# A change to a kernel

A Trainium2 kernel in raw Bass. Each change is traced through the code before it is run; then its result is given, and at the end why.

## The inputs

From the reference program:

~~~python
kernel_name = 'mk_recurrent_d1_jaxref_r4_19575c'
_drawn_inputs = setup_inputs
def setup_inputs(seed: int=0):
    np.random.seed(seed)
    _w = jnp.asarray
    def _L0_attn_setup():
        import jax, jax.numpy as jnp
        import numpy as np
        def soft_clamp(x, lo, hi, sharpness):
            c = (hi + lo) / 2.0
            r = (hi - lo) / 2.0
            xn = (x - c) / (r + 1e-08)
            return jnp.tanh(xn * sharpness) / sharpness * r + c
        key = jax.random.key(seed)
        ks = jax.random.split(key, 7)
        B, L, D, N = (2, 512, 256, 16)
        x = jax.random.normal(ks[0], (B, L, D), dtype=jnp.float32)
        Wdt = jax.random.normal(ks[1], (D, D), dtype=jnp.float32) * 0.02
        bdt = jnp.full((D,), -2.0, dtype=jnp.float32)
        WB = jax.random.normal(ks[2], (N, D), dtype=jnp.float32) * (1.0 / np.sqrt(D))
        WC = jax.random.normal(ks[3], (N, D), dtype=jnp.float32) * (1.0 / np.sqrt(D))
        A_log = jax.random.normal(ks[4], (D, N), dtype=jnp.float32) * 0.1
        Dp = jnp.full((D,), 0.1, dtype=jnp.float32)
        return {'x': x, 'Wdt': Wdt, 'bdt': bdt, 'WB': WB, 'WC': WC, 'A_log': A_log, 'Dp': Dp}
    _L0_attn_in = _L0_attn_setup()
    def _L0_ffn_setup():
        import jax, jax.numpy as jnp
        import numpy as np
        import math
        N_EXP = 8
        TOP_K = 2
        CAPACITY_FACTOR = 1.25
        def _capacity(num_tokens):
            cap = math.floor(TOP_K * CAPACITY_FACTOR * num_tokens / N_EXP)
            cap += cap % 2
            return int(cap)
        key = jax.random.key(seed)
        k1, k2, k3, k4 = jax.random.split(key, 4)
        B, C, d = (4, 256, 256)
        x = jax.random.normal(k1, (B, C, d), dtype=jnp.float32)
        w_g = jax.random.normal(k2, (d, N_EXP), dtype=jnp.float32) * 0.02
        c_fc = jax.random.normal(k3, (N_EXP, d, 4 * d), dtype=jnp.float32) * 0.02
        c_proj = jax.random.normal(k4, (N_EXP, 4 * d, d), dtype=jnp.float32) * 0.02
        return {'x': x, 'w_g': w_g, 'c_fc': c_fc, 'c_proj': c_proj}
    _L0_ffn_in = _L0_ffn_setup()
    _d = {'L0_attn_x': _L0_attn_in['x'], 'L0_attn_Wdt': _L0_attn_in['Wdt'], 'L0_attn_bdt': _L0_attn_in['bdt'], 'L0_attn_WB': _L0_attn_in['WB'], 'L0_attn_WC': _L0_attn_in['WC'], 'L0_attn_A_log': _L0_attn_in['A_log'], 'L0_attn_Dp': _L0_attn_in['Dp'], 'L0_ffn_w_g': _L0_ffn_in['w_g'], 'L0_ffn_c_fc': _L0_ffn_in['c_fc'], 'L0_ffn_c_proj': _L0_ffn_in['c_proj']}
    _x0 = _d['L0_attn_x']
    _d['L0_attn_x'] = jax.random.normal(jax.random.fold_in(jax.random.key(seed), 1), (4, 1024, 256), dtype=_x0.dtype)
    del _x0
    return _d
def setup_inputs(seed=0):
    import zlib
    import numpy as np
    out = dict(_drawn_inputs(seed))
    spreads = {'L0_attn_bdt': (-2.0, 0.6), 'L0_attn_Dp': (0.10000000149011612, 0.6)}
    factors = {'L0_attn_Wdt': 8.0, 'L0_attn_A_log': 8.0}
    for name, (base, spread) in spreads.items():
        noise = np.random.default_rng([zlib.crc32(name.encode()), seed]).standard_normal(out[name].shape)
        drawn = base * np.exp(spread * noise) if base else spread * noise
        out[name] = jnp.asarray(drawn.astype(out[name].dtype))
    for name, factor in factors.items():
        out[name] = (out[name] * factor).astype(out[name].dtype)
    return out
~~~

## The kernel

This version passes the check below. Parts that the changes do not touch are left out, as marked.

~~~python
from contextlib import ExitStack
import concourse.bass as bass
from concourse import mybir
NB, NT, D, NS = 4, 1024, 256, 16
NE, CAP, FF = 8, 1280, 1024
P = 128
DH = D // P
TOK = NB * NT
TILES = TOK // P
CH = NT // P
HALF = 64
NHALF = NT // HALF
BLK = 16
NBLK = NT // BLK
BPB = P // BLK
QUAD = 4
QPB = BLK // QUAD
RING = 2 * BLK
# ... lines 19 to 27 stand in the diff
DT_LO, DT_HI, SHARP = 0.001, 0.1, 0.5
DT_C, DT_R = (DT_HI + DT_LO) / 2, (DT_HI - DT_LO) / 2
# ... lines 30 to 36 stand in the diff
    ctx = ExitStack()
    with ctx:
        def sb(name, shape, dt=f32):
# ... lines 40 to 47 stand in the diff
        ident = sb("ident", [P, P])
        ones = sb("ones", [P, P])
        bsum = sb("bsum", [P, P])
        winmask = sb("winmask", [P, 8])
        zeros = sb("zeros", [P, 2 * D])
# ... lines 53 to 55 left out
        a16 = sb("a16", [P, DH * NS])
        be = sb("be", [P, NT, 2])
        ccol = sb("ccol", [P, BLK + NT])
# ... lines 59 to 66 stand in the diff
        def take(n):
            at[0] += n
            assert at[0] <= ARENA, at[0]
            return arena[:, at[0] - n:at[0]]
        SD = NB * DH * HALF
        tanhb = take(2 * P * HALF).rearrange("p (f s t) -> p f s t", f=2, t=HALF)
        stage = take(2 * 2 * SD).rearrange("p (f w s) -> p f w s", f=2, w=2)
        da = take(RING * P).rearrange("p (t d) -> p t d", d=P)
        ur = take(RING * P).rearrange("p (t d) -> p t d", d=P)
        hr = take(RING * P).rearrange("p (t d) -> p t d", d=P)
        win = take(BLK * NG * WIN).rearrange("p (t c g) -> p t c g", g=NG, c=WIN)
        xt = take(DH * TS).rearrange("p (k s) -> p k s", k=DH)
# ... lines 79 to 86 stand in the diff
        vv = take(P)
        junk = take(2 * P).rearrange("p (f d) -> p f d", f=2)
# ... lines 89 to 96 left out
        at2 = [0]
        def lay(n):
            at2[0] += n
            assert at2[0] <= ARENA, at2[0]
            return arena[:, at2[0] - n:at2[0]]
        xnat = lay(TILES * D).rearrange("p (b i d) -> p b i d", b=NB, i=CH)
        xnT = lay(CH * DH * NB * P).rearrange("p (i k b t) -> p i k b t", i=CH, k=DH, b=NB)
        spl = lay(CH * DH * NB * P).rearrange("p (i k m) -> p i k m", i=CH, k=DH)
# ... lines 105 to 111 stand in the diff
        wdt_sb = lay(DH * D).rearrange("p (k m) -> p k m", k=DH)
        wb_sb = lay(DH * 32).rearrange("p (k m) -> p k m", k=DH)
        wc_sb = lay(DH * 32).rearrange("p (k m) -> p k m", k=DH)
# ... lines 115 to 119 left out
        JT = TILES
# ... lines 121 to 130 left out
        keepm = lay(NE * 2 * JT).rearrange("p (e k j) -> p e k j", e=NE, k=2)
        lows = lay(P)
        top = lay(2 * JT).rearrange("p (k j) -> p k j", k=2)
# ... lines 134 to 145 stand in the diff
            assert at3[0] <= ARENA, at3[0]
            return arena[:, at3[0] - n:at3[0]]
        GR = 4
        xl = end(2 * GR * D).rearrange("p (f g d) -> p f g d", f=2, g=GR)
        yl = end(2 * GR * D).rearrange("p (f g d) -> p f g d", f=2, g=GR)
        g0 = end(2 * GR * D).rearrange("p (f g d) -> p f g d", f=2, g=GR)
        g1 = end(2 * GR * D).rearrange("p (f g d) -> p f g d", f=2, g=GR)
# ... lines 153 to 155 left out
        ps = [ctx.enter_context(nc.psum_tensor(f"ps{i}", [P, 512], f32)) for i in range(8)]
        ld_x = [sem(f"ld_x{k}") for k in range(CH)]
        ld_w = sem("ld_w")
        ld_v = sem("ld_v")
        memz = sem("memz")
        padz = sem("padz")
# ... lines 162 to 165 left out
        xn_ready = sem("xn_ready")
# ... lines 167 to 172 left out
        sp_ready = sem("sp_ready")
# ... lines 174 to 184 left out
        dxn_ready = sem("dxn_ready")
        dx_done = [sem(f"dx_done{k}") for k in range(2)]
        lg_ps = sem("lg_ps")
        rt_in = sem("rt_in")
# ... lines 189 to 191 left out
        gap_exp = sem("gap_exp")
        route_ready = sem("route_ready")
# ... lines 194 to 200 stand in the diff
        h_ready = sem("h_ready")
        q_ready = sem("q_ready")
# ... lines 203 to 206 left out
        ta_ps = sem("ta_ps")
# ... lines 208 to 211 left out
        tanh_done = sem("tanh_done")
        stage_in = sem("stage_in")
# ... lines 214 to 219 left out
        decay_ready = sem("decay_ready")
        y_out = sem("y_out")
        dx_in = sem("dx_in")
        xrow_in = sem("xrow_in")
        xt_tp = sem("xt_tp")
        xt_in = sem("xt_in")
        mm1_ps = sem("mm1_ps")
        gelu_done = sem("gelu_done")
        mm2_ps = sem("mm2_ps")
        ye_sb = sem("ye_sb")
        ye_out = sem("ye_out")
        wf_in = sem("wf_in")
        wp_in = sem("wp_in")
        fin_x = [sem(f"fin_x{k}") for k in range(2)]
        fin_y = [sem(f"fin_y{k}") for k in range(2)]
        fin_g = [sem(f"fin_g{k}") for k in range(2)]
        f_half = sem("f_half")
        f_ready = sem("f_ready")
# ... lines 238 to 246 left out
        for i in range(TPE):
            work += [("up", i, j, 4) for j in range(FC // 2)] + [("turn", i, 0, 1)] + [("down", i, c, 8) for c in range(2)]
        total = sum(w[3] for w in work)
        by_quad, n = [[] for _ in range(P // QUAD)], 0
# ... lines 251 to 256 stand in the diff
            for i in range(CH):
                sp.dma_start(xnat[:, :, i, :], xn_tok[:, :, i, :]).then_inc(ld_x[i], 16)
            sp.dma_start(wdt_sb, wdtT.rearrange("(k p) m -> p k m", p=P)).then_inc(ld_w, 16)
            sp.dma_start(wb_sb, wb.rearrange("(k p) m -> p k m", p=P)).then_inc(ld_w, 16)
            sp.dma_start(wc_sb, wc.rearrange("(k p) m -> p k m", p=P)).then_inc(ld_w, 16)
            sp.dma_start(wg_sb, w_g.rearrange("(k p) m -> p k m", p=P)).then_inc(ld_w, 16)
# ... lines 263 to 274 stand in the diff
                sp.wait_ge(fst_ready, i + 1)
                for h in range(2):
                    sp.dma_start(feed[2 * i + h, :, 0, :].rearrange("p (g t) -> p g t", t=HALF),
                                 dtc[:, i % 2].rearrange("p (g h t) -> p h g t", h=2, t=HALF)[:, h]).then_inc(fst_done[i % 2], 16)
                sp.dma_start(feed[2 * i:2 * i + 2, :, 1, :].rearrange("h p s -> p h s"),
                             dxc[:, i % 2].rearrange("p (h s) -> p h s", h=2)).then_inc(fst_done[i % 2], 16)
            sp.dma_start(feed[NHALF, :, 0, :], dtc[:, 1, 0:SD]).then_inc(fst_done[0], 16)
            sp.dma_start(feed[NHALF, :, 1, :], dxc[:, 1, 0:SD]).then_inc(fst_done[0], 16)
            sp.wait_ge(fst_done[0], 48 * CH // 2 + 32)
            sp.wait_ge(fst_done[1], 48 * CH // 2)
# ... lines 285 to 317 stand in the diff
                        sp.wait_ge(tanh_done, m * 2 + f + 1)
# ... lines 319 to 329 stand in the diff
            sp.wait_ge(decay_ready, NHALF + 1)
            sp.wait_ge(ta_ps, NT // QUAD + 1)
            sp.wait_ge(y_out, 16 * (NBLK + 2) + 1)
            for i in range(CH):
                if i >= 2:
# ... lines 335 to 340 stand in the diff
            sp.wait_ge(o_ready, CH)
# ... lines 342 to 349 stand in the diff
            n = [0]
            def made(ins):
                n[0] += 1
                ins.then_inc(consts, 1)
            g.memset(zeros[:, :], 0.0).then_inc(memz, 1)
# ... lines 355 to 360 left out
            made(g.memset(dtbias[:, :], -DT_C * SHARP / (DT_R + 1e-8)))
            made(g.memset(lows, 1.0))
# ... lines 363 to 369 stand in the diff
            pk = pick[:, :, :].rearrange("p t (g n) -> p t g n", g=NG)
            made(g.affine_select(out=pk, in_=pk, compare_op=ALU.not_equal, fill=1.0, base=0,
                                 pattern=[[-NG, BLK], [-1, NG], [0, NS]], channel_multiplier=1))
            q4 = bsum[:, :].rearrange("p (b c) -> p b c", b=NB)
            made(g.affine_select(out=q4, in_=q4, compare_op=ALU.is_ge, fill=0.0, base=0,
                                 pattern=[[-32, NB], [0, 32]], channel_multiplier=1))
# ... lines 376 to 387 left out
            for i in range(CH + 3):
# ... lines 389 to 391 left out
                if i >= 3:
# ... lines 393 to 414 stand in the diff
                pool.wait_ge(m_ready, count)
                g.tensor_tensor(sv[:, slot, 1:2], mx, neghalf[:, 0:1], ALU.pow).then_inc(s_ready, 1)
            def windows(half, ccols, count, blk):
                pool.wait_ge(s_ready, count)
                g.tensor_tensor(cs, ccols, sv[:, half * BLK:(half + 1) * BLK, 1], ALU.mult).then_inc(cs_ready, 1)
                pool.wait_ge(cs_ready, blk)
# ... lines 421 to 445 stand in the diff
            links = [0]
# ... lines 447 to 488 left out
            v.tensor_scalar(a16[:, :], alog, -1.0 / 16.0, None, ALU.mult).then_inc(a_ready, 1)
            hops = [0]
            def hop(ins):
                hops[0] += 1
                ins.then_inc(rt_chain, 1)
# ... lines 494 to 500 stand in the diff
                hop(v.tensor_reduce(out=top[:, k, :], in_=cur.rearrange("p e j -> p j e"), axis=AX.X, op=ALU.max))
                hop(v.tensor_tensor(tmp, cur, top[:, k, :].unsqueeze(1).broadcast_to([P, NE, JT]), ALU.is_equal))
# ... lines 503 to 517 left out
            hop(v.tensor_tensor(inc, inc, tot, ALU.subtract))
            hop(v.tensor_tensor(inc, inc, ps[7][:, :].rearrange("p (e k j) -> p e k j", e=NE, k=2), ALU.add))
# ... lines 520 to 534 stand in the diff
                v.tensor_copy(dsb, ps[5][:, P:2 * P]).then_inc(e_chain, 1)
                dve.wait_ge(e_chain, i + 1)
                v.scalar_tensor_tensor(be[:, cols, 1], ps[5][:, 0:P], 1.0 / CLAMP ** 2, dsb, ALU.mult, ALU.mult).then_inc(e_used, 1)
            dve.wait_ge(bc_sb, CH)
            for i in range(CH):
# ... lines 540 to 547 left out
                v.tensor_tensor(dxc[:, i % 2].rearrange("p (t b k) -> p k b t", b=NB, k=DH),
                                dtc[:, i % 2].rearrange("p (k b t) -> p k b t", k=DH, b=NB), xnT[:, i], ALU.mult).then_inc(fst_ready, 1)
# ... lines 550 to 556 stand in the diff
            dve.wait_ge(loop_go, 5)
            for s_, c_ in ((T_ready, BLK), (v_ready, BLK), (ac_ready, BLK), (m_ready, BLK), (h_ready, BLK), (q_ready, BLK)):
                dve.sem_inc(s_, c_)
# ... lines 560 to 595 left out
            def last_product(i):
# ... lines 597 to 600 left out
                v.tensor_tensor(sl[:, f], sl[:, f], yl[:, f], ALU.mult).then_inc(f_mul, 1)
                dve.wait_ge(f_mul, i + 1)
                if i >= 2:
                    dve.wait_ge(o_out[f], 16 * (i // 2))
# ... lines 605 to 611 stand in the diff
                    v.tensor_scalar(fm[:, f, b, :], g0[:, f, b, :], wsel[:, 0, b * CH + i:b * CH + i + 1], None,
                                    ALU.mult).then_inc(f_half, 1)
                for b in range(NB):
                    dve.wait_ge(f_half, NB * i + b + 1)
                    v.scalar_tensor_tensor(fm[:, f, b, :], g1[:, f, b, :], wsel[:, 1, b * CH + i:b * CH + i + 1],
                                           fm[:, f, b, :], ALU.mult, ALU.add).then_inc(f_ready, 1)
# ... lines 618 to 621 left out
        def _(act):
# ... lines 623 to 629 left out
            act.wait_ge(consts, CONSTS)
            a.activation(alog, alog, ACT.Tanh, scale=0.1).then_inc(a_tanh, 1)
# ... lines 632 to 637 stand in the diff
                    last = a.activation(xnT[:, i, k].rearrange("p b t -> p (b t)"), ps[TURN_BANKS[i % 2][k]][:, :], ACT.Copy)
                last.then_inc(xt_sb, 1)
            turned(0)
            for i in range(CH):
# ... lines 642 to 646 left out
                for k in range(DH):
                    a.activation(rel[:, i % 2, k, :], ps[2 + k][:, :], ACT.Relu, bias=bdt_sb[:, k:k + 1])
                    last = a.activation(spl[:, i, k, :], ps[2 + k][:, :], ACT.Abs, bias=bdt_sb[:, k:k + 1])
                last.then_inc(z_used, 1)
                act.wait_ge(z_used, i + 1)
                link(a.activation(spl[:, i], spl[:, i], ACT.Exp, scale=-1.0))
                a.activation(spl[:, i], spl[:, i], ACT.Ln, bias=1.0).then_inc(sp_half, 1)
# ... lines 654 to 659 stand in the diff
                if i + 2 < CH:
                    soft_clamp(i + 2)
                if i == 0:
# ... lines 663 to 672 stand in the diff
            act.sem_inc(da_done, 2)
# ... lines 674 to 702 stand in the diff
                a.activation(ysb, ps[3][:, 0:P], ACT.Copy).then_inc(y_sb, 1)
            with act.Fori(0, CH) as m:
                for g in range(BPB):
# ... lines 706 to 709 left out
                    for q in range(QPB):
# ... lines 711 to 724 left out
                        for kind, i, j, _ in by_quad[g * QPB + q]:
                            if kind == "up":
                                if j == 0:
                                    act.wait_ge(mm2_ps, m * (TPE * 2) + (i * 2 + 1))
                                act.wait_ge(mm1_ps, m * (TPE * FC // 2) + (i * FC // 2 + j + 2))
                                a.activation(hid[:, 2 * j:2 * j + 2, :].rearrange("p c s -> p (c s)"), ps[4 + j % 2][:, :],
                                             ACT.Gelu).then_inc(gelu_done, 1)
                            elif kind == "turn":
                                act.wait_ge(xt_tp, m * TPE + (i + 2))
# ... lines 734 to 740 stand in the diff
                        if g % 4 == 0 and q == 0:
                            act.wait_ge(stage_in, m * 32 + (16 * (f + 2)))
                            act.wait_ge(ta_ps, m * (P // QUAD) + (f * (HALF // QUAD) + 1))
                        last = tanh_ops(1 - f, 2 * (QPB * (g % 4) + q), 2)
# ... lines 745 to 757 left out
        def _(pe):
# ... lines 759 to 770 left out
            for i in range(CH):
# ... lines 772 to 789 left out
                for b in range(NB):
                    j = b * CH + i
                    for k in range(DH):
                        last = t.matmul(ps[6][:, j * NE:(j + 1) * NE], xnT[:, i, k, b, :], wg_sb[:, k, :],
                                        start=k == 0, stop=k == DH - 1)
                if i == CH - 1:
                    last.then_inc(lg_ps, 1)
            pe.wait_ge(rt_in, 1)
# ... lines 798 to 803 stand in the diff
                    pe.wait_ge(e_used, i)
                for b in range(NB):
                    for k in range(DH):
                        t.matmul(ps[5][32 * b:32 * b + 32, 0:P], ones[:, 0:32], sq[:, k, b * P:(b + 1) * P],
# ... lines 808 to 813 stand in the diff
            pe.sem_inc(mm1_ps, 1)
            pe.sem_inc(mm2_ps, 1)
            pe.sem_inc(y_done, 1)
            pe.sem_inc(ta_ps, 1)
            def turn_rows(n):
                for k in range(DH):
# ... lines 820 to 832 stand in the diff
                pe.wait_ge(dx_in, (n + 1) * 16)
                t.matmul(ps[3][:, 0:P], ident[:, :], dxt, start=True, stop=False)
                for j in range(BLK):
                    last = t.matmul(ps[3][:, 0:P], win[:, j, BLK - 1 - j:2 * BLK - 1 - j, :].rearrange("p c g -> p (c g)"), hr[:, half * BLK + j, :],
# ... lines 837 to 839 left out
            with pe.Fori(0, CH) as m:
                for g in range(BPB):
# ... lines 842 to 845 left out
                    for q in range(QPB):
# ... lines 847 to 858 left out
                        for kind, i, j, _ in by_quad[g * QPB + q]:
                            if kind == "up":
# ... lines 861 to 864 left out
                                pe.wait_ge(gelu_done, m * (TPE * FC // 2) + (i * FC // 2 + j + 1))
                                for c in range(2):
                                    for k in range(DH):
                                        last = t.matmul(ps[4 + j % 2][:, c * TS:(c + 1) * TS],
                                                        wf[:, k, (2 * j + c) * P:(2 * j + c + 1) * P], xt[:, k, :],
# ... lines 870 to 876 stand in the diff
                                    if i == 0:
                                        pe.wait_ge(wp_in, m * 16 + 16)
                                    pe.wait_ge(gelu_done, m * (TPE * FC // 2) + ((i + 1) * FC // 2 + 2))
                                    pe.wait_ge(ye_sb, m * TPE + (i + 1))
                                for k in range(FC):
                                    last = t.matmul(ps[7][:, j * D:(j + 1) * D], hid[:, k, j * P:(j + 1) * P], wp[:, k, :],
# ... lines 883 to 923 left out
~~~

## The check

Each version is built for the chip and then run in the instruction-level simulator with its race detector on. The run must end, and the outputs must be finite and agree with the reference within bounds. A version can fail by a data race, a semaphore race, a deadlock, NaN or inf, wrong values, a read of memory that it has not written, or a refusal by the build. The simulator fills memory that was never written with NaN and refuses most reads of bytes that still belong to an earlier tile.

## Change 1, to the kernel above

~~~diff
--- before.py
+++ after.py
@@ -19,9 +19,8 @@
 SLOTS = NE * CAP
 TS = 256
 TPE = CAP // TS
-PADROWS = 2 * TS
-TRASH = SLOTS + PADROWS
-XE_ROWS = TRASH + 2 * TOK
+SC = SLOTS // P
+EC = CAP // P
 YPAD = 2 * BLK
 FC = FF // P
 CLAMP = 20.0
@@ -30,7 +29,7 @@
 WIN = 2 * BLK - 1
 NG = NB * DH
 TURN_BANKS = ((0, 1), (5, 7))
-CONSTS = 20
+CONSTS = 22
 def build(nc, x, wdtT, bdt, wb, wc, a_log, dpar, w_g, c_fc, c_proj, out):
     f32, bf16, i32 = mybir.dt.float32, mybir.dt.bfloat16, mybir.dt.int32
     ALU, ACT, AX = mybir.AluOpType, mybir.ActivationFunctionType, mybir.AxisListType
@@ -40,8 +39,8 @@
             return ctx.enter_context(nc.sbuf_tensor(name, shape, dt))
         def sem(name):
             return ctx.enter_context(nc.semaphore(name))
-        xe = nc.dram_tensor("xe", (XE_ROWS, D), f32, kind="Internal").ap()
-        ye = nc.dram_tensor("ye", (SLOTS, D), f32, kind="Internal").ap()
+        xnd = nc.dram_tensor("xnd", (TOK + P, D), f32, kind="Internal").ap()
+        moe = nc.dram_tensor("moe", (2 * TOK + P, D), f32, kind="Internal").ap()
         feed = nc.dram_tensor("feed", (NHALF + 1, P, 2, NB * DH * HALF), f32, kind="Internal").ap()
         dx = nc.dram_tensor("dx", (NT + YPAD, NB, D), f32, kind="Internal").ap()
         ys = nc.dram_tensor("ys", (NT + YPAD, NB, D), f32, kind="Internal").ap()
@@ -59,8 +58,10 @@
         mv = sb("mv", [P, TILES, 2])
         rstd = sb("rstd", [P, TILES])
         wsel = sb("wsel", [P, 2, TILES])
-        src_i = sb("src_i", [P, 2, TILES], i32)
-        dst_i = sb("dst_i", [P, 2, TILES], i32)
+        slot_src = sb("slot_src", [P, SC + EC], i32)
+        slot_dst = sb("slot_dst", [P, SC], i32)
+        src_now = sb("src_now", [P, EC], i32)
+        dst_now = sb("dst_now", [P, EC], i32)
         ARENA = 40704
         arena = sb("arena", [P, ARENA])
         at = [0]
@@ -79,8 +80,8 @@
         hid = take(FC * TS).rearrange("p (k s) -> p k s", k=FC)
         xrow = take(2 * D).rearrange("p (c d) -> p c d", c=2)
         yrow = take(2 * D).rearrange("p (c d) -> p c d", c=2)
-        wf = sb("wf", [P, DH, FF])
-        wp = sb("wp", [P, FC, D])
+        wf = sb("wf", [P, DH, FF])[:, :, :]
+        wp = sb("wp", [P, FC, D])[:, :, :]
         ysb = take(P)
         xin = take(P)
         dxt = take(P)
@@ -105,7 +106,7 @@
         rel = lay(2 * DH * NB * P).rearrange("p (f k m) -> p f k m", f=2, k=DH)
         dtc = lay(2 * 2 * SD).rearrange("p (f s) -> p f s", f=2)
         dxc = lay(2 * 2 * SD).rearrange("p (f s) -> p f s", f=2)
-        sq = lay(DH * NB * P).rearrange("p (k m) -> p k m", k=DH)
+        sq = rel[:, 0]
         sqb = lay(P)
         dsb = lay(P)
         dxn = lay(2 * NB * D).rearrange("p (f b d) -> p f b d", f=2, b=NB)
@@ -134,12 +135,25 @@
         eix = lay(2 * JT).rearrange("p (k j) -> p k j", k=2)
         rank = lay(2 * JT).rearrange("p (k j) -> p k j", k=2)
         keep = lay(2 * JT).rearrange("p (k j) -> p k j", k=2)
-        row = lay(2 * JT).rearrange("p (k j) -> p k j", k=2)
-        trash = lay(2 * JT).rearrange("p (k j) -> p k j", k=2)
-        trash_i = lay(2 * JT).bitcast(i32).rearrange("p (k j) -> p k j", k=2)
+        lo = lay(2 * JT).rearrange("p (k j) -> p k j", k=2)
+        hi = lay(2 * JT).rearrange("p (k j) -> p k j", k=2)
+        rank_i = lay(2 * JT).bitcast(i32).rearrange("p (k j) -> p k j", k=2)
+        lo_i = lay(2 * JT).bitcast(i32).rearrange("p (k j) -> p k j", k=2)
+        hi_i = lay(2 * JT).bitcast(i32).rearrange("p (k j) -> p k j", k=2)
+        rowid = lay(2 * JT).rearrange("p (k j) -> p k j", k=2)
+        rowid_i = lay(2 * JT).bitcast(i32).rearrange("p (k j) -> p k j", k=2)
+        cols_i = lay(P).bitcast(i32)
+        cols = lay(P)
+        pcol = lay(1)
+        acc = lay(SC)
+        free = lay(SC)
+        dt0 = lay(SD)
+        lohot = wp.rearrange("p k d -> p (k d)").rearrange("p (f n c) -> p f n c", f=2, n=8)
+        wflat = wf.rearrange("p k d -> p (k d)")
+        hihot = wflat[:, 0:8 * SC].rearrange("p (n c) -> p n c", n=8)
+        hirow = wflat[:, 8 * SC:24 * SC].rearrange("p (f n c) -> p f n c", f=2, n=8)
         pw = lay(4 * JT).rearrange("p (k j) -> p k j", k=4)
         alog = lay(DH * NS)
-        prologue_words = at2[0]
         at3 = [0]
         def end(n):
             at3[0] += n
@@ -194,7 +208,14 @@
         a_tanh = sem("a_tanh")
         a_exp = sem("a_exp")
         a_ready = sem("a_ready")
-        scat_done = sem("scat_done")
+        xn_out = sem("xn_out")
+        lo_ready = sem("lo_ready")
+        hi_half = sem("hi_half")
+        hi_ready = sem("hi_ready")
+        hot_used = sem("hot_used")
+        slots_ready = sem("slots_ready")
+        dt0_ready = sem("dt0_ready")
+        rows_staged = sem("rows_staged")
         loop_go = sem("loop_go")
         init_win = sem("init_win")
         T_ready = sem("T_ready")
@@ -251,6 +272,16 @@
         for w in work:
             by_quad[min(P // QUAD - 1, (n + w[3] // 2) * (P // QUAD) // total)].append(w)
             n += w[3]
+        at_step = {}
+        for qd, items in enumerate(by_quad):
+            for kind, i, j, _ in items:
+                if kind == "turn" or (kind == "down" and j == 1):
+                    for c in range(2):
+                        k = qd * QUAD - BLK + 2 * QUAD
+                        while k in at_step:
+                            k += 1
+                        at_step[k] = (kind, i, c)
+        assert min(at_step) >= 0 and max(at_step) < P, at_step
         block = ctx.enter_context(nc.Block())
         @block.sync
         def _(sp):
@@ -263,12 +294,9 @@
             sp.dma_start(bdt_sb, bdt.rearrange("(k p) -> p k", p=P), allow_slow_non_contiguous=True).then_inc(ld_v, 16)
             sp.dma_start(alog.rearrange("p (k n) -> p k n", k=DH), a_log.rearrange("(k p) n -> p k n", p=P)).then_inc(ld_v, 16)
             sp.dma_start(dpb, dpar.rearrange("(a d) -> a d", a=1).broadcast_to([P, D])).then_inc(ld_v, 16)
-            sp.wait_ge(memz, 1)
-            sp.dma_start(xe[0:TRASH, :].rearrange("(r p) d -> p r d", p=P),
-                         zeros[:, 0:D].unsqueeze(1).broadcast_to([P, TRASH // P, D])).then_inc(padz, 16)
-            for b in range(NB):
-                sp.dma_start(dx[0:YPAD, b, :], zeros[0:YPAD, 0:D]).then_inc(padz, 16)
-            for i in range(CH):
+            for i in range(CH):
+                sp.wait_ge(xn_ready, i + 1)
+                sp.dma_start(xnd[0:TOK, :].rearrange("(b i p) d -> p b i d", p=P, i=CH)[:, :, i, :], xnat[:, :, i, :]).then_inc(xn_out, 16)
                 sp.wait_ge(dxn_ready, i + 1)
                 sp.dma_start(dx_tok[:, i], dxn[:, i % 2]).then_inc(dx_done[i % 2], 16)
             for i in range(CH):
@@ -285,33 +313,21 @@
             for k in range(2):
                 sp.wait_ge(dx_done[k], 16 * CH // 2)
             sp.sem_inc(loop_go, 1)
+            sp.wait_ge(padz, 16 * (NB + 3))
             sp.wait_ge(loop_go, 5)
             sp.sem_inc(y_out, 1)
-            sp.sem_inc(ye_out, 1)
             sp.dma_start(stage[:, 0, :, :], feed[0]).then_inc(stage_in, 16)
-            sp.dma_start(xrow, xe[0:TS, :].rearrange("(c p) d -> p c d", p=P)).then_inc(xrow_in, 16)
-            sp.wait_ge(xt_tp, 1)
-            sp.dma_start(xrow, xe[TS:2 * TS, :].rearrange("(c p) d -> p c d", p=P)).then_inc(xrow_in, 16)
             def load_dx(n, at):
                 sp.wait_ge(y_done, n + 1)
                 sp.dma_start(dxt, dx[at, :, :].rearrange("t b (k d) -> (t b k) d", k=DH)).then_inc(dx_in, 16)
             def store_y(n, at):
                 sp.wait_ge(y_sb, n + 1)
                 sp.dma_start(ys[at, :, :].rearrange("t b (k d) -> (t b k) d", k=DH), ysb).then_inc(y_out, 16)
-            def experts_rows(m, kind, i, j):
-                if kind == "turn":
-                    sp.wait_ge(xt_tp, m * TPE + i + 2)
-                    sp.dma_start(xrow, xe[bass.ds(m * CAP + (i + 2) * TS, TS), :]
-                                 .rearrange("(c p) d -> p c d", p=P)).then_inc(xrow_in, 16)
-                if kind == "down" and j == 1:
-                    sp.wait_ge(ye_sb, m * TPE + i + 2)
-                    sp.dma_start(ye[bass.ds(m * CAP + i * TS, TS), :]
-                                 .rearrange("(c p) d -> p c d", p=P), yrow).then_inc(ye_out, 16)
             with sp.Fori(0, CH) as m:
                 sp.wait_ge(mm1_ps, m * (TPE * FC // 2) + 1)
-                sp.dma_start(wf[:, :, :], c_fc[bass.ds(m, 1), :, :].rearrange("e (k p) f -> p (e k) f", p=P)).then_inc(wf_in, 16)
+                sp.dma_start(wf, c_fc[bass.ds(m, 1), :, :].rearrange("e (k p) f -> p (e k) f", p=P)).then_inc(wf_in, 16)
                 sp.wait_ge(mm2_ps, m * (TPE * 2) + 1)
-                sp.dma_start(wp[:, :, :], c_proj[bass.ds(m, 1), :, :].rearrange("e (k p) d -> p (e k) d", p=P)).then_inc(wp_in, 16)
+                sp.dma_start(wp, c_proj[bass.ds(m, 1), :, :].rearrange("e (k p) d -> p (e k) d", p=P)).then_inc(wp_in, 16)
                 for g in range(BPB):
                     if g % 4 == 0:
                         f = g // 4
@@ -319,11 +335,7 @@
                         sp.dma_start(stage[:, 1 - f, :, :].rearrange("p w s -> p (w s)"),
                                      feed[bass.ds(m * 2 + f + 1, 1), :, :, :].rearrange("h p w s -> p (h w s)")).then_inc(stage_in, 16)
                     load_dx(m * BPB + g, bass.ds(m * P + g * BLK, BLK))
-                    for kind, i, j, _ in sum(by_quad[g * QPB:g * QPB + 2], []):
-                        experts_rows(m, kind, i, j)
                     store_y(m * BPB + g, bass.ds(m * P + g * BLK, BLK))
-                    for kind, i, j, _ in sum(by_quad[g * QPB + 2:(g + 1) * QPB], []):
-                        experts_rows(m, kind, i, j)
             for n in range(NBLK, NBLK + 2):
                 load_dx(n, slice(n * BLK, (n + 1) * BLK))
                 store_y(n, slice(n * BLK, (n + 1) * BLK))
@@ -335,6 +347,11 @@
                     sp.wait_ge(o_ready, i - 1)
                 sp.dma_start(xl[:, i % 2], xn_tok[:, :, i, :]).then_inc(fin_x[i % 2], 16)
                 sp.dma_start(yl[:, i % 2], ys_tok[:, i]).then_inc(fin_y[i % 2], 16)
+                if i == 0:
+                    sp.wait_ge(ye_out, 32 * NE * TPE + 1)
+                for k, to in enumerate((g0, g1)):
+                    sp.dma_start(to[:, i % 2], moe[k * TOK:(k + 1) * TOK, :].rearrange("(b i p) d -> p b i d", p=P, i=CH)[:, :, i, :])\
+                        .then_inc(fin_g[i % 2], 16)
                 if i >= 1:
                     sp.wait_ge(o_ready, i)
                     sp.dma_start(out_tok[:, :, i - 1, :], ol[:, (i - 1) % 2]).then_inc(o_out[(i - 1) % 2], 16)
@@ -342,8 +359,7 @@
             sp.dma_start(out_tok[:, :, CH - 1, :], ol[:, (CH - 1) % 2]).then_inc(o_out[(CH - 1) % 2], 16)
             for k in range(2):
                 sp.wait_ge(o_out[k], 16 * CH // 2)
-            sp.wait_ge(padz, 16 * (NB + 1))
-            sp.wait_ge(ye_out, 16 * NE * TPE + 1)
+            sp.wait_ge(xn_out, 16 * CH)
         @block.gpsimd
         def _(pool):
             g = nc.gpsimd
@@ -363,7 +379,9 @@
             made(g.memset(keepm, 1.0))
             made(g.memset(ccol[:, 0:BLK], 0.0))
             made(g.iota(iom_i, pattern=[[1, NE], [0, JT]], base=-NE, channel_multiplier=0))
-            made(g.iota(trash_i, pattern=[[TOK, 2], [P, JT]], base=TRASH, channel_multiplier=1))
+            made(g.iota(rowid_i, pattern=[[TOK, 2], [P, JT]], base=-2 * TOK, channel_multiplier=1))
+            made(g.iota(cols_i, pattern=[[1, P]], base=0, channel_multiplier=0))
+            made(g.memset(slot_src[:, SC:], 0))
             pool.wait_ge(consts, n[0])
             made(g.affine_select(out=ident[:, :], in_=ident[:, :], compare_op=ALU.not_equal, fill=1.0, base=0,
                                  pattern=[[-1, P]], channel_multiplier=1))
@@ -393,22 +411,35 @@
                     c = i - 3
                     pool.wait_ge(sp_half, c + 1)
                     g.tensor_tensor(spl[:, c], spl[:, c], rel[:, c % 2], ALU.add).then_inc(sp_ready, 1)
-            pool.wait_ge(padz, 16 * (NB + 1))
-            pool.wait_ge(route_ready, 1)
-            pool.wait_ge(xn_ready, CH)
-            for b in range(NB):
-                for i in range(CH):
-                    for k in range(2):
-                        g.indirect_dma_start(
-                            out=xe, out_offset=bass.IndirectOffsetOnAxis(ap=dst_i[:, k, b * CH + i:b * CH + i + 1], axis=0),
-                            in_=xnat[:, b, i, :], in_offset=None,
-                            bounds_check=XE_ROWS - 1, oob_is_err=True).then_inc(scat_done, 16)
-            pool.wait_ge(scat_done, 16 * 2 * TILES)
+            for n in range(CH):
+                pool.wait_ge(hi_half, n + 1)
+                if n >= 2:
+                    pool.wait_ge(hot_used, n - 1)
+                g.tensor_tensor(hirow[:, n % 2], hihot,
+                                rowid.rearrange("p k j -> p (k j)")[:, 8 * n:8 * (n + 1)].unsqueeze(2).broadcast_to([P, 8, SC]),
+                                ALU.mult).then_inc(hi_ready, 1)
             pool.sem_inc(loop_go, 1)
             pool.wait_ge(loop_go, 5)
             g.memset(win, 0.0).then_inc(init_win, 1)
             g.memset(sv, 1.0).then_inc(init_win, 1)
             pool.wait_ge(init_win, 2)
+            pool.sem_inc(ye_out, 1)
+            def gather(c, rows):
+                g.indirect_dma_start(out=xrow[:, c, :], out_offset=None, in_=xnd,
+                                     in_offset=bass.IndirectOffsetOnAxis(ap=rows, axis=0),
+                                     bounds_check=TOK + P - 1, oob_is_err=True).then_inc(xrow_in, 16)
+            def scatter(c, rows):
+                g.indirect_dma_start(out=moe, out_offset=bass.IndirectOffsetOnAxis(ap=rows, axis=0),
+                                     in_=yrow[:, c, :], in_offset=None,
+                                     bounds_check=2 * TOK + P - 1, oob_is_err=True).then_inc(ye_out, 16)
+            pool.wait_ge(slots_ready, 1)
+            pool.wait_ge(xn_out, 16 * CH)
+            pool.wait_ge(padz, 16 * (NB + 3))
+            gather(0, slot_src[:, 0:1])
+            gather(1, slot_src[:, 1:2])
+            pool.wait_ge(xt_tp, 1)
+            gather(0, slot_src[:, 2:3])
+            gather(1, slot_src[:, 3:4])
             pool.sem_inc(win_ready, 1)
             pool.sem_inc(s_ready, BLK)
             def scale_of(slot, count):
@@ -421,25 +452,31 @@
                 pool.wait_ge(y_done, blk + 1)
                 g.tensor_tensor(win[:, :, BLK - 1, :], cs.unsqueeze(2).broadcast_to([P, BLK, NG]),
                                 winmask[:, :].unsqueeze(1).broadcast_to([P, BLK, NG]), ALU.mult).then_inc(win_ready, 1)
-            with pool.Fori(0, NT // RING) as r:
-                for k in range(RING):
-                    scale_of((k - 1) % RING, r * RING + (k + 1 + BLK))
+            with pool.Fori(0, CH) as m:
+                for k in range(P):
+                    if k in at_step and at_step[k][2] == 0:
+                        kind, i, _ = at_step[k]
+                        if kind == "turn":
+                            pool.wait_ge(xt_tp, m * TPE + (i + 2))
+                        else:
+                            pool.wait_ge(ye_sb, m * TPE + (i + 2))
+                    scale_of((k - 1) % RING, m * P + (k + 1 + BLK))
                     if k % BLK == 0:
-                        windows(1 - k // BLK, ccol[:, bass.ds(r * RING + k, BLK)], r * RING + (k + 1 + BLK), r * 2 + (k // BLK + 1))
+                        windows(1 - k // BLK % 2, ccol[:, bass.ds(m * P + k, BLK)], m * P + (k + 1 + BLK), m * BPB + (k // BLK + 1))
+                    if k == 1:
+                        pool.wait_ge(xrow_in, m * (32 * TPE) + 64)
+                        pool.wait_ge(ye_out, m * (32 * TPE) + 1)
+                        g.tensor_copy(src_now[:, :], slot_src[:, bass.ds(m * EC + 4, EC)]).then_inc(rows_staged, 1)
+                        g.tensor_copy(dst_now[:, :], slot_dst[:, bass.ds(m * EC, EC)]).then_inc(rows_staged, 1)
+                        pool.wait_ge(rows_staged, m * 2 + 2)
+                    if k in at_step:
+                        kind, i, c = at_step[k]
+                        if kind == "turn":
+                            gather(c, src_now[:, 2 * i + c:2 * i + c + 1])
+                        else:
+                            scatter(c, dst_now[:, 2 * i + c:2 * i + c + 1])
             scale_of(RING - 1, NT + 1 + BLK)
             windows(1, ccol[:, NT:NT + BLK], NT + 1 + BLK, NBLK + 1)
-            pool.wait_ge(ye_out, 16 * NE * TPE + 1)
-            pool.wait_ge(decay_ready, NHALF + 1)
-            pool.wait_ge(ta_ps, NT // QUAD + 1)
-            for i in range(CH):
-                if i >= 2:
-                    pool.wait_ge(f_ready, NB * (i - 1))
-                for b in range(NB):
-                    for k, to in enumerate((g0, g1)):
-                        g.indirect_dma_start(
-                            out=to[:, i % 2, b, :], out_offset=None, in_=ye,
-                            in_offset=bass.IndirectOffsetOnAxis(ap=src_i[:, k, b * CH + i:b * CH + i + 1], axis=0),
-                            bounds_check=SLOTS - 1, oob_is_err=True).then_inc(fin_g[i % 2], 16)
         @block.vector
         def _(dve):
             v = nc.vector
@@ -494,7 +531,9 @@
                 dve.wait_ge(rt_chain, hops[0])
             dve.wait_ge(lg_ps, 1)
             hop(v.tensor_copy(iom, iom_i))
-            hop(v.tensor_copy(trash, trash_i))
+            hop(v.tensor_copy(rowid, rowid_i))
+            hop(v.tensor_copy(cols, cols_i))
+            hop(v.tensor_scalar(pcol, rowid[:, 0, 0:1], float(2 * TOK), None, ALU.add))
             hop(v.tensor_copy(lg, ps[6][:, 0:NE * JT].rearrange("p (j e) -> p e j", e=NE)))
             for k in range(2):
                 cur = lg if k == 0 else lgw
@@ -520,15 +559,29 @@
             hop(v.tensor_tensor(inc, inc, ohf, ALU.mult))
             hop(v.tensor_reduce(out=rank, in_=inc.rearrange("p e k j -> p k j e"), axis=AX.X, op=ALU.add))
             hop(v.tensor_scalar(keep, rank, float(CAP), None, ALU.is_lt))
-            hop(v.tensor_scalar(row, eix, float(NE), float(CAP), ALU.add, ALU.mult))
-            hop(v.tensor_tensor(row, row, rank, ALU.add))
-            hop(v.tensor_tensor(rank, row, keep, ALU.mult))
-            hop(v.tensor_copy(src_i[:, :, :], rank))
-            hop(v.tensor_tensor(row, row, trash, ALU.subtract))
-            hop(v.tensor_tensor(row, row, keep, ALU.mult))
-            hop(v.tensor_tensor(row, row, trash, ALU.add))
-            v.tensor_copy(dst_i[:, :, :], row)
+            hop(v.tensor_copy(rank_i, rank))
+            v.tensor_scalar(lo_i, rank_i, P - 1, None, ALU.bitwise_and)
+            hop(v.tensor_scalar(hi_i, rank_i, P.bit_length() - 1, None, ALU.logical_shift_right))
+            v.tensor_copy(lo, lo_i)
+            v.tensor_copy(hi, hi_i)
+            hop(v.tensor_scalar(eix, eix, float(NE), float(EC), ALU.add, ALU.mult))
+            hop(v.scalar_tensor_tensor(hi, hi, 1.0, eix, ALU.add, ALU.add))
+            hop(v.tensor_tensor(hi, hi, keep, ALU.mult))
+            v.tensor_scalar(hi, hi, -1.0, None, ALU.add).then_inc(rt_in, 1)
             v.tensor_tensor(wsel[:, :, :], pw[:, 2:4, :], keep, ALU.mult).then_inc(route_ready, 1)
+            def one_hot(n):
+                def each(a, c):
+                    return a.rearrange("p k j -> p (k j)")[:, 8 * n:8 * (n + 1)].unsqueeze(2).broadcast_to([P, 8, c])
+                if n >= 2:
+                    dve.wait_ge(hot_used, n - 1)
+                v.tensor_tensor(lohot[:, n % 2], cols.unsqueeze(1).broadcast_to([P, 8, P]), each(lo, P), ALU.is_equal)\
+                    .then_inc(lo_ready, 1)
+                if n >= 1:
+                    dve.wait_ge(hi_ready, n)
+                else:
+                    dve.wait_ge(rt_in, 2)
+                v.tensor_tensor(hihot, cols[:, 0:SC].unsqueeze(1).broadcast_to([P, 8, SC]), each(hi, SC), ALU.is_equal)\
+                    .then_inc(hi_half, 1)
             def norm_of_input(i):
                 cols = slice(i * P, (i + 1) * P)
                 dve.wait_ge(e_ps, i + 1)
@@ -550,7 +603,20 @@
                 if i >= 1:
                     norm_of_input(i - 1)
                 v.tensor_tensor(sqb, be[:, i * P:(i + 1) * P, 0], be[:, i * P:(i + 1) * P, 0], ALU.mult).then_inc(sqb_ready, 1)
+                one_hot(i)
+                if i == 0:
+                    v.tensor_scalar(dt0.rearrange("p (g t) -> p g t", t=HALF),
+                                    spl[:, 0].rearrange("p k (b h t) -> p h (k b) t", b=NB, h=2)[:, 0],
+                                    DT_R / SHARP, DT_C, ALU.mult, ALU.add).then_inc(dt0_ready, 1)
             norm_of_input(CH - 1)
+            dve.wait_ge(hot_used, CH)
+            hop(v.tensor_scalar(acc, ps[7][:, 0:SC], float(2 * TOK), None, ALU.add))
+            hop(v.tensor_scalar(free, acc, float(2 * TOK), pcol, ALU.is_equal, ALU.mult))
+            hop(v.tensor_tensor(acc, acc, free, ALU.add))
+            v.tensor_copy(slot_dst[:, :], acc)
+            hop(v.tensor_scalar(free, acc, float(TOK), -float(TOK), ALU.is_ge, ALU.mult))
+            hop(v.tensor_tensor(free, free, acc, ALU.add))
+            v.tensor_copy(slot_src[:, 0:SC], free).then_inc(slots_ready, 1)
             dve.wait_ge(e_used, CH)
             dve.wait_ge(route_ready, 1)
             dve.sem_inc(loop_go, 1)
@@ -605,7 +671,7 @@
                 v.tensor_tensor(ol[:, f], sl[:, f], xl[:, f], ALU.add).then_inc(o_ready, 1)
             for i in range(CH):
                 f = i % 2
-                dve.wait_ge(fin_g[f], 16 * 2 * NB * (i // 2 + 1))
+                dve.wait_ge(fin_g[f], 32 * (i // 2 + 1))
                 if i >= 2:
                     dve.wait_ge(silu_done, i - 1)
                 for b in range(NB):
@@ -632,6 +698,14 @@
             act.wait_ge(a_tanh, 1)
             a.activation(alog, alog, ACT.Exp, scale=10.0).then_inc(a_exp, 1)
             a.preload_act_table_set("natural_log_exp_and_others")
+            act.wait_ge(memz, 1)
+            act.wait_ge(ld_x[CH - 1], 16)
+            for k in range(2):
+                act.dma_start(moe[k * TOK:(k + 1) * TOK, :].rearrange("(r p) d -> p r d", p=P),
+                              zeros[:, 0:D].unsqueeze(1).broadcast_to([P, TILES, D])).then_inc(padz, 16)
+            act.dma_start(xnd[TOK:TOK + P, :], zeros[:, 0:D]).then_inc(padz, 16)
+            for b in range(NB):
+                act.dma_start(dx[0:YPAD, b, :], zeros[0:YPAD, 0:D]).then_inc(padz, 16)
             def turned(i):
                 act.wait_ge(xt_ps, i + 1)
                 for k in range(DH):
@@ -654,6 +728,13 @@
             def soft_clamp(i):
                 act.wait_ge(sp_ready, i + 1)
                 a.activation(spl[:, i], spl[:, i], ACT.Tanh, bias=dtbias[:, :], scale=SHARP / (DT_R + 1e-8)).then_inc(th_ready, 1)
+            def tanh_ops(f, first, count, dt_=None):
+                src = (stage[:, f, 0, :] if dt_ is None else dt_).rearrange("p (k b t) -> p b k t", b=NB, k=DH)
+                dst = tanhb[:, f, :, :].rearrange("p (b k n) t -> p b k n t", b=NB, k=DH)
+                for c in range(first, first + count):
+                    k, n_ = divmod(c, NS)
+                    last = a.activation(dst[:, :, k, n_, :], src[:, :, k, :], ACT.Tanh, scale=a16[:, c:c + 1])
+                return last
             soft_clamp(0)
             soft_clamp(1)
             for i in range(CH):
@@ -663,10 +744,19 @@
                     act.wait_ge(gap_ready, 1)
                     a.activation(pw[:, 3, :], pw[:, 0, :], ACT.Exp).then_inc(gap_exp, 1)
                 act.wait_ge(fst_ready, i + 1)
+                if i == 0:
+                    act.wait_ge(sp_ready, CH)
                 if i >= 1:
                     act.wait_ge(e_ps, i)
                 a.activation(sq.rearrange("p k (b t) -> p k b t", b=NB), dxc[:, i % 2].rearrange("p (t b k) -> p k b t", b=NB, k=DH),
                              ACT.Square).then_inc(sq_ready, 1)
+                if i == 0:
+                    act.wait_ge(xn_out, 16 * CH)
+                    act.wait_ge(dxn_ready, CH)
+                    act.wait_ge(a_ready, 1)
+                    act.wait_ge(dt0_ready, 1)
+                last = tanh_ops(0, 4 * i, 4, dt0)
+            last.then_inc(tanh_done, 1)
             act.wait_ge(sq_ready, CH)
             act.sem_inc(loop_go, 1)
             act.wait_ge(loop_go, 5)
@@ -674,29 +764,19 @@
             act.sem_inc(u_done, 1)
             act.sem_inc(gelu_done, 2)
             act.sem_inc(ye_sb, 1)
-            def tanh_ops(f, first, count):
-                src = stage[:, f, 0, :].rearrange("p (k b t) -> p b k t", b=NB, k=DH)
-                dst = tanhb[:, f, :, :].rearrange("p (b k n) t -> p b k n t", b=NB, k=DH)
-                for c in range(first, first + count):
-                    k, n_ = divmod(c, NS)
-                    last = a.activation(dst[:, :, k, n_, :], src[:, :, k, :], ACT.Tanh, scale=a16[:, c:c + 1])
-                return last
             def decay_ops(f):
                 for c in range(4):
                     flat = tanhb[:, f, c * 32:(c + 1) * 32, :].rearrange("p s t -> p (s t)")
                     last = a.activation(flat, flat, ACT.Exp, scale=16.0)
                 return last
-            act.wait_ge(a_ready, 1)
-            act.wait_ge(stage_in, 16)
-            tanh_ops(0, 0, DH * NS).then_inc(tanh_done, 1)
             act.wait_ge(tanh_done, 1)
             decay_ops(0).then_inc(decay_ready, 1)
-            act.wait_ge(xt_tp, 1)
-            a.activation(xt.rearrange("p k s -> p (k s)"), ps[6][:, :], ACT.Copy).then_inc(xt_in, 1)
             def inputs_out_of_psum(n):
                 act.wait_ge(x_ps, n + 1)
                 a.activation(xin, ps[3][:, P:2 * P], ACT.Copy).then_inc(x_sb, 1)
             inputs_out_of_psum(0)
+            act.wait_ge(xt_tp, 1)
+            a.activation(xt.rearrange("p k s -> p (k s)"), ps[6][:, :], ACT.Copy).then_inc(xt_in, 1)
             def y_out_of_psum(n):
                 act.wait_ge(y_done, n + 2)
                 act.wait_ge(y_out, n * 16 + 1)
@@ -734,7 +814,7 @@
                                 a.activation(xt.rearrange("p k s -> p (k s)"), ps[6][:, :], ACT.Copy).then_inc(xt_in, 1)
                             elif j == 1:
                                 act.wait_ge(mm2_ps, m * (TPE * 2) + (i * 2 + 3))
-                                act.wait_ge(ye_out, m * (16 * TPE) + (i * 16 + 1))
+                                act.wait_ge(ye_out, m * (32 * TPE) + (i * 32 + 1))
                                 a.activation(yrow.rearrange("p c d -> p (c d)"), ps[7][:, :], ACT.Copy).then_inc(ye_sb, 1)
                         if q == QPB - 1:
                             inputs_out_of_psum(m * BPB + (g + 1))
@@ -798,6 +878,13 @@
             flat = ohb.rearrange("p e k j -> p (e k j)")
             t.matmul(ps[7][:, :], lows, flat, start=True, stop=True)
             t.matmul(ps[6][:, :], ones[:, :], flat, start=True, stop=True).then_inc(rank_ps, 1)
+            def slots(n):
+                pe.wait_ge(lo_ready, n + 1)
+                pe.wait_ge(hi_ready, n + 1)
+                for c in range(8):
+                    last = t.matmul(ps[7][:, 0:SC], lohot[:, n % 2, c, :], hirow[:, n % 2, c, :],
+                                    start=n == 0 and c == 0, stop=n == CH - 1 and c == 7)
+                last.then_inc(hot_used, 1)
             for i in range(CH):
                 pe.wait_ge(sq_ready, i + 1)
                 if i >= 1:
@@ -808,6 +895,7 @@
                                  start=k == 0, stop=k == DH - 1)
                 pe.wait_ge(sqb_ready, i + 1)
                 t.matmul(ps[5][:, P:2 * P], bsum[:, :], sqb, start=True, stop=True).then_inc(e_ps, 1)
+                slots(i)
             pe.wait_ge(e_ps, CH)
             pe.sem_inc(loop_go, 1)
             pe.wait_ge(loop_go, 5)
@@ -820,13 +908,13 @@
                     for c in range(2):
                         last = t.transpose(ps[6][:, k * TS + c * P:k * TS + (c + 1) * P], xrow[:, c, k * P:(k + 1) * P], ident[:, :])
                 return last
-            pe.wait_ge(xrow_in, 16)
-            turn_rows(0).then_inc(xt_tp, 1)
             def turn_inputs(f, block_):
                 c = block_ * P
                 return t.transpose(ps[3][:, P:2 * P], stage[:, f, 1, c:c + P], ident[:, :])
             pe.wait_ge(stage_in, 16)
             turn_inputs(0, 0).then_inc(x_ps, 1)
+            pe.wait_ge(xrow_in, 32)
+            turn_rows(0).then_inc(xt_tp, 1)
             def output(n, count, half):
                 pe.wait_ge(win_ready, n + 1)
                 pe.wait_ge(h_ready, count)
@@ -870,7 +958,7 @@
                                                         start=k == 0, stop=k == DH - 1)
                                 last.then_inc(mm1_ps, 1)
                             elif kind == "turn":
-                                pe.wait_ge(xrow_in, m * (16 * TPE) + 16 * (i + 2))
+                                pe.wait_ge(xrow_in, m * (32 * TPE) + 32 * (i + 2))
                                 turn_rows(i + 1).then_inc(xt_tp, 1)
                             else:
                                 if j == 0:
~~~

### Trace

1. Inventory, in diff order.
- Constants: SC=80, EC=10; CONSTS 20→22.
- DRAM: `xe`/`ye` become `xnd` and `moe`.
- SBUF: `slot_src` (90 columns), `slot_dst` (80), `src_now`, `dst_now`. `wf`/`wp` become APs, `sq` becomes `rel[:, 0]`, and routing scratch, `dt0` and one-hots over `wf`/`wp` are added.
- Semaphores: eight new ones replace `scat_done`.
- `at_step` schedules Pool DMAs.
- SP stores `xnd`, drops expert-row traffic and loads `g0`/`g1` plainly.
- Pool builds `hirow`, gathers and scatters.
- DVE builds slot tables and `dt0`.
- ACT issues the padding DMAs and runs the first tanh in the prologue.
- PE accumulates slots in ps[7].

2. Constants. The `trash_i` iota goes; `rowid_i`, `cols_i` and the `slot_src` tail memset arrive. That is net +2, matching 20→22.

3. Space. `lay` loses 1024 (`sq`) and 192 words. It gains 448+256+1+160+512 = 1377, so +161 words. Separate tables grow by 62 words. The full arena sum needs omitted lines, and growth is small. `lohot` is 2·8·128 = 2048 words, all of `wp`. `hihot` 640 plus `hirow` 1280 is 1920 of `wf`'s 2048.

4. Does `sq` over `rel[:, 0]` clobber softplus input? Before Square(0), ACT executes `act.wait_ge(sp_ready, CH)`, so all Pool adds reading `rel` have ended. Closed.

5. Slot arithmetic. `lo = rank & 127`, and hi becomes rank>>7 + 10e + 1, times keep, minus 1. Kept entries reach 0..79; dropped ones are -1 and match no column. `rowid` runs -8192..-1, so an occupied slot is never zero. After +8192 an occupied slot holds its row; an empty one holds 8192, and `free` adds p. Source subtracts 4096 for values ≥4096, so an empty slot reads 4096+p, a zeroed `xnd` row. Bounds 4223 and 8319 hold. The (b i p) order of `xnd` matches j*128+p.

6. DVE dependencies. `lo_i` has no increment, but the following hop on `hi_i` completes later on the same FIFO engine and is waited for. The copies of lo and hi are covered by the eix hop. one_hot(0) waits `rt_in` 2; PE's earlier wait for 1 is met by the first increment, ordered before it.

7. One-hot ring. n=0: DVE writes lohot[0] and hihot, and Pool writes hirow[0] after hi_half 1. n=1: DVE waits hi_ready 1 before rewriting hihot. n=2: both wait hot_used 1. n=7: both wait hot_used 6. PE's only start is n=0,c=0 in ps[7]; the intervening norm products use ps[5], another bank. The Trainium skill's PSUM page ties clearing to one bank, so the sum survives. DVE waits hot_used 8 before reading ps[7] and before loop_go, which also protects `wf`/`wp` from weight DMAs.

8. Could the ACT prologue deadlock? ACT i=0 squares first, then waits for xn_out 128, dxn_ready 8, a_ready and dt0_ready. SP's second loop supplies the stores without needing later ACT work. DVE reaches dt0 after one_hot(0), which needs only routing already fed by ACT's gap exponential. PE can proceed with sq_ready 1. No cycle in the printed lines.

9. Prologue tanh writes `tanhb[:,0]`, words 0..8191, exactly `xnat`. Stores and dxn readers are waited for. PE transposes were already evacuated by ACT through `turned`. Closed.

10. Does the last tanh read of `dt0` precede loop reuse? ACT's `act.wait_ge(sq_ready, CH)` covers Square(7), but `tanh_ops(0, 28, 4, dt0)` comes after it. `act.sem_inc(loop_go, 1)` can issue before that tanh completes: the Trainium skill's PSUM page says sequencer increments wait only for dispatch. The wait on tanh_done follows the release. Thus a new owner of dt0's bytes could race. Printed loop buffers reach word 39040 with `junk`; dt0 is near the end of the prologue layout, and both exact ranges depend on omitted declarations. Most loop writers depend on decay_ready; early ones include `stage`, `win`, `sv`, `xrow` and `dxt`. The exact overlap is in omitted lines, so this remains a risk rather than a finding.

11. Loop schedule. Work totals 165. Turn positions give quads 3, 9, 15, 22, 28 and steps 4, 28, 52, 80, 104. Down positions give quads 5, 12, 18, 24, 31 and steps 12, 40, 64, 88, 116. Each takes the next step for c=1; maximum 117, and all exceed the staging step k=1.

12. Gather counts. Initially four gathers give 64. PE's first turn waits 32, its loop m=0,i=0 waits 64, and then xt_tp=2 lets Pool refill. For m=7 staging waits 1184 = 64+7·160, every prior gather. Columns 74..83 fit 90. Scatter: ye_out starts at 1 and each tile adds 32. ACT before tile i waits 160m+32i+1, covering both halves; Pool waits ye_sb 5m+i+2. Counts agree.

13. Could the blocked Pool starve the recurrence? At step 4 it waits on PE quad 3, at 12 on ACT quad 5. The formula places each wait eight steps after the quad's sixteen-step lead. Internal recurrence waits are partly omitted; no printed line closes a cycle.

14. Do pad rows collide? Within one scatter, 8192+p is unique per partition. Across scatter(4,0) and scatter(4,1), an expert with fewer than 1152 tokens writes some identical pad rows, with no ye_out wait between. The DMA page says two such DMAs are not ordered. The pad rows are never read, since final loads cover rows below 8192, so values are safe. It is a race only if data-dependent destinations are tracked exactly; the earlier code gave every dropped token its own row, so it does not settle this.

15. Final reads. SP waits ye_out 32·40+1 = 1281 before the first moe load; fin_g gets 32 per chunk, matching DVE. Reuse at i≥2 follows `o_ready, i - 1`. Padding totals 2+1+4 = 7 DMAs = 16·(NB+3).

16. Weighing. Values, counts and ring reuse agree. The riskiest accesses are the shared pad rows and dt0's last read, both possible races rather than established ones. For the main new data path, the `xt_tp`, `xrow_in`, `ye_sb` and `ye_out` waits close reuse. A pass is somewhat more likely than a reported race.

Verdict before the run: it passes the check (chance of passing: 60 in 100).

### Result

The version failed with a semaphore race.

~~~text
SemaphoreRace: PE (I-3833) waits for semaphore $172 stage_in >= 16, which can be met by SP (I-141) (incremented it to 16) and also by SP (I-172) (incremented it to 32): on hardware the wait may pass after either.
~~~

## Trying a fix

PE's wait `stage_in >= 16` is for `feed[0]`, loaded by SP I-141. I-172 is likely the first loop load into `stage[:, 1 - f]`. Before it SP waits for `mm1_ps >= 1` and `mm2_ps >= 1`, which PE presets, and `tanh_done >= 1`. Formerly ACT awaited `stage_in` 16 before that tanh; the change computes it from `dt0` in the prologue, so I-172 is ordered after neither I-141's completion nor PE's wait. SP can supply that order once. Waiting in ACT's prologue would deadlock, since SP loads only after `loop_go` 5. Later loads follow ACT's `stage_in` waits. The same loss of order appears at two releases: the last `dt0` tanh (step 10) and the `slot_src` copy reading `free` may outlive `loop_go`; both get waits.

~~~diff
--- before.py
+++ after.py
@@ -318,4 +318,5 @@
             sp.sem_inc(y_out, 1)
             sp.dma_start(stage[:, 0, :, :], feed[0]).then_inc(stage_in, 16)
+            sp.wait_ge(stage_in, 16)
             def load_dx(n, at):
                 sp.wait_ge(y_done, n + 1)
@@ -619,4 +620,5 @@
             v.tensor_copy(slot_src[:, 0:SC], free).then_inc(slots_ready, 1)
             dve.wait_ge(e_used, CH)
+            dve.wait_ge(slots_ready, 1)
             dve.wait_ge(route_ready, 1)
             dve.sem_inc(loop_go, 1)
@@ -759,4 +761,5 @@
             last.then_inc(tanh_done, 1)
             act.wait_ge(sq_ready, CH)
+            act.wait_ge(tanh_done, 1)
             act.sem_inc(loop_go, 1)
             act.wait_ge(loop_go, 5)
~~~

The second stage load now follows the full first count, so it cannot help meet PE's wait for 16. The ACT and DVE waits name increments already issued by their own engines, so no cycle, count or space total changes. What remains is whatever the first message hid: chiefly the pad rows that two scatters of one tile both write, if destinations are tracked exactly, and the omitted loop waits. A pass is more likely than not. Chance of passing: 70 in 100.

The patched version stopped with an error in the simulator.

~~~text
RuntimeError: Attempt to update semaphore #189 ye_out in software dma but it must start at 0 and instead its value is 1
~~~

### A second try, on top of the first

The `stage_in` message is gone; the run now stops at a second fault, hidden until then. Semaphore #189, `ye_out`, holds 1 when a software DMA first increments it, and must hold 0. The change moved the stores from SP to Pool's `scatter` but kept the preset as `pool.sem_inc(ye_out, 1)`. `xrow_in` has no preset. Dropping it would leave register waits for 0, which the printed loops avoid. A Pool DMA of zeros into `moe`'s never-read pad rows can supply the base instead: it adds 16 from 0, and all three waits exchange their 1 for 16. Pad rows shared by a tile's two scatters (step 14) are an unordered overlap too, so the second scatter now waits for the first: 16 + 160m + 32i + 16.

~~~diff
--- before.py
+++ after.py
@@ -350,5 +350,5 @@
                 sp.dma_start(yl[:, i % 2], ys_tok[:, i]).then_inc(fin_y[i % 2], 16)
                 if i == 0:
-                    sp.wait_ge(ye_out, 32 * NE * TPE + 1)
+                    sp.wait_ge(ye_out, 32 * NE * TPE + 16)
                 for k, to in enumerate((g0, g1)):
                     sp.dma_start(to[:, i % 2], moe[k * TOK:(k + 1) * TOK, :].rearrange("(b i p) d -> p b i d", p=P, i=CH)[:, :, i, :])\
@@ -425,5 +425,6 @@
             g.memset(sv, 1.0).then_inc(init_win, 1)
             pool.wait_ge(init_win, 2)
-            pool.sem_inc(ye_out, 1)
+            pool.wait_ge(memz, 1)
+            g.dma_start(moe[2 * TOK:2 * TOK + P, :], zeros[:, 0:D]).then_inc(ye_out, 16)
             def gather(c, rows):
                 g.indirect_dma_start(out=xrow[:, c, :], out_offset=None, in_=xnd,
@@ -467,5 +468,5 @@
                     if k == 1:
                         pool.wait_ge(xrow_in, m * (32 * TPE) + 64)
-                        pool.wait_ge(ye_out, m * (32 * TPE) + 1)
+                        pool.wait_ge(ye_out, m * (32 * TPE) + 16)
                         g.tensor_copy(src_now[:, :], slot_src[:, bass.ds(m * EC + 4, EC)]).then_inc(rows_staged, 1)
                         g.tensor_copy(dst_now[:, :], slot_dst[:, bass.ds(m * EC, EC)]).then_inc(rows_staged, 1)
@@ -476,4 +477,6 @@
                             gather(c, src_now[:, 2 * i + c:2 * i + c + 1])
                         else:
+                            if c == 1:
+                                pool.wait_ge(ye_out, m * (32 * TPE) + (i * 32 + 32))
                             scatter(c, dst_now[:, 2 * i + c:2 * i + c + 1])
             scale_of(RING - 1, NT + 1 + BLK)
@@ -818,5 +821,5 @@
                             elif j == 1:
                                 act.wait_ge(mm2_ps, m * (TPE * 2) + (i * 2 + 3))
-                                act.wait_ge(ye_out, m * (32 * TPE) + (i * 32 + 1))
+                                act.wait_ge(ye_out, m * (32 * TPE) + (i * 32 + 16))
                                 a.activation(yrow.rearrange("p c d -> p (c d)"), ps[7][:, :], ACT.Copy).then_inc(ye_sb, 1)
                         if q == QPB - 1:
~~~

All increments of `ye_out` now come from Pool DMAs, starting at 0. ACT's first wait for 16 also puts the zero store before every scatter through `ye_sb`. The total is 16 + 32·40 = 1296, SP's final wait. The new wait in Pool depends only on a scatter already issued, so it closes no cycle. Omitted loop waits and a later fault in the recurrence remain the risk; a pass is likely. Chance of passing: 72 in 100.

The patched version passed the check.

The run confirms that both reported faults are gone; the patched version was not run on a chip. The patch cures them and keeps the change. It gives up the overlap of a tile's two scatters. That wait and the ACT and DVE waits before `loop_go` were not tested alone, so their need is unproven. The first try's statement that later stage loads follow ACT's `stage_in` waits rests on left-out lines, since the loop's raise of `tanh_done` is not printed.

## Why change 1 failed

With two DMAs in flight on one semaphore, a count below their sum does not show which has landed; the Trainium skill's DMA page states this. Before the change, `tanh_done` carried the proof of the first landing to SP, because ACT raised it only after its own wait for that load.

A chip is exposed too: the page reports stale partitions from this pattern, since early completions of the later DMA fill the count. PE could transpose unlanded words of `stage`.

The second fault has its rule on the same page: a semaphore used by a DMA must be 0 at its first DMA use. Before the change, SP both preset the counter and issued the stores that raised it, so no software DMA touched it. That version passed the check, and the passing patch keeps `sp.sem_inc(y_out, 1)` before SP's stores: the message speaks of software DMAs, while the page's rule makes no such distinction.

The trace in hindsight. Step 9 holds for the bytes it examines, but it stops too early. It examined the moved tanh only for its write to `tanhb[:,0]` and ended "Closed". It never listed what left with the old call, `act.wait_ge(stage_in, 16)`, and no step counted `stage_in`. Asking whether the new producer of `tanh_done` still implied a landed stage load would have shown the fault in printed lines.

Step 12 noted that `ye_out` starts at 1 and checked only the arithmetic, which was consistent. It did not ask whether a semaphore raised by Pool's DMAs may start there; step 15's total of 1281 rests on the same preset.

Step 14 found a real overlap: the two scatters of a tile can write identical pad rows while both are in flight. No message reported it. The patched version orders them, so the run does not show whether the check would have objected.

Step 10's question about `dt0` is likewise neither shown nor refuted, since the patched version adds a wait there. Step 16 weighed only memory races, and so missed both the semaphore race and the preset.

To carry over. When a change moves the work behind a semaphore to an earlier place, list the waits that the old producer made first. Check whether another engine used that semaphore to keep a later DMA's increments out of a wait that counts only an earlier DMA. The later DMA is safe when it is ordered after that wait, or after the increments that the wait counts; two DMAs may be in flight together when the wait counts both in full. When DMAs move to another engine, check the starting value of their semaphore as well as its counts.
